# A change to a kernel

A Trainium2 kernel in Tile. Each change is traced through the code before it is run; then its result is given, and at the end why.

## The inputs

From the reference program:

~~~python
kernel_name = 'mk_hybrid_d1_jaxref_r8_52dbc0'
~~~

The reference program's inputs, by name, type and shape:

~~~text
L0_attn_a_x: float32 [4, 1024, 128]
L0_attn_a_Wq: float32 [128, 128]
L0_attn_a_Wk: float32 [128, 128]
L0_attn_a_Wv: float32 [128, 128]
L0_attn_a_Wo: float32 [128, 128]
L0_attn_b_ln_g: float32 [128]
L0_attn_b_ln_b: float32 [128]
L0_attn_b_W_in: float32 [128, 512]
L0_attn_b_conv_w: float32 [256, 4]
L0_attn_b_conv_b: float32 [256]
L0_attn_b_W_xp: float32 [256, 40]
L0_attn_b_W_dt: float32 [8, 256]
L0_attn_b_b_dt: float32 [256]
L0_attn_b_A_log: float32 [256, 16]
L0_attn_b_D_param: float32 [256]
L0_attn_b_W_out: float32 [256, 128]
L0_attn_b_res_scale: float32 [1]
L0_ffn_k0: bool [256, 512]
L0_ffn_k1: bool [512, 512]
L0_ffn_k2: bool [512, 128]
L0_ffn_s0: float32 []
L0_ffn_s1: float32 []
L0_ffn_s2: float32 []
~~~

## The kernel

This version passes the check below. Parts that the changes do not touch are left out, as marked.

~~~python
from contextlib import ExitStack, contextmanager
from itertools import chain
import concourse.bass as bass
import concourse.tile as tile
from concourse import bass_utils, mybir
from concourse._compat import with_exitstack
F32 = mybir.dt.float32
BF16 = mybir.dt.bfloat16
I32 = mybir.dt.int32
U8 = mybir.dt.uint8
F32R = mybir.dt.float32r
AF = mybir.ActivationFunctionType
ALU = mybir.AluOpType
AX = mybir.AxisListType
PSUM = bass.MemoryType.PSUM
P = 128
B, T, C = 4, 1024, 128
NP = B // 2
R = 64
NT = T // R
H, HD = 16, 8
W = 32
# ... lines 23 to 25 left out
FF = 512
E, N, DC, DR = 256, 16, 4, 8
NH = E // P
CH = 512
@with_exitstack
def hybrid_kernel(ctx: ExitStack, tc: tile.TileContext, x, Wq, Wk, Wv, Wo, ln_g, ln_b, W_in, conv_w,
# ... lines 32 to 34 left out
    class InOrder:
        def __init__(self, engine):
            self.engine = engine
# ... lines 38 to 42 left out
    ve, te, sc, gp = (InOrder(e) for e in (nc.vector, nc.tensor, nc.scalar, nc.gpsimd))
    const = ctx.enter_context(tc.tile_pool(name="const", bufs=1))
    xpool = ctx.enter_context(tc.tile_pool(name="xpool", bufs=1))
    small = ctx.enter_context(tc.tile_pool(name="small", bufs=4))
    dram = ctx.enter_context(tc.tile_pool(name="dram", bufs=1, space=bass.MemoryType.DRAM))
    pools = []
    def bank(name):
        return pools[-1].tile([P, CH], F32, tag="ps", name=name)
    @contextmanager
    def banks(n):
        with tc.tile_pool(name=f"psum{len(pools)}", bufs=n, space=PSUM) as pool:
            pools.append(pool)
            yield
            pools.pop()
    xs = []
    for bp in range(NP):
# ... lines 59 to 61 left out
        for bp in range(NP):
# ... lines 63 to 69 left out
    ident = const.tile([P, P], F32, name="ident")
# ... lines 71 to 73 left out
    spread = const.tile([P, N, P], BF16, name="spread")
    def tables():
        with tc.tile_pool(name="setup", bufs=1) as setup:
# ... lines 77 to 104 left out
    def ln_stats(src, name):
        st = small.tile([P, 4, 6], F32, tag="st", name=f"st_{name}")
        mv = small.tile([P, 4, 2], F32, tag="mv", name=f"mv_{name}")
        for i in range(4):
            ve.bn_stats(st[:, i, :], src[:, i, :])
            ve.bn_aggr(mv[:, i, :], st[:, i, :])
        rs = small.tile([P, 4], F32, tag="rs", name=f"rs_{name}")
        gp.tensor_scalar_add(rs, mv[:, :, 1:2].rearrange("p m o -> p (m o)"), EPS)
        gp.tensor_tensor(rs, rs, minus_half, ALU.pow)
        return mv, rs
    def ln_apply(dst, src, stats, name):
        mv, rs = stats
        nm = small.tile([P, 4], F32, tag="nm", name=f"nm_{name}")
        ve.scalar_tensor_tensor(nm, mv[:, :, 0:1].rearrange("p m o -> p (m o)"), -1.0, rs, ALU.mult, ALU.mult)
        for i in range(4):
            sc.activation(dst[:, i, :], src[:, i, :], AF.Identity, bias=nm[:, i : i + 1], scale=rs[:, i : i + 1])
    def attention(actx):
        wp = actx.enter_context(tc.tile_pool(name="attw", bufs=1))
        ap2 = actx.enter_context(tc.tile_pool(name="att2", bufs=2))
# ... lines 124 to 126 left out
        tiles = [(bp, m) for bp in range(NP) for m in range(NT)]
# ... lines 128 to 143 left out
        gp.memset(kxs[1], 0.0)
        def weights_in():
            wt = spare("wt")
            for i in range(4):
                te.transpose(wt[:, i * C : (i + 1) * C], wsrc[i], ident)
            sc.copy(wqkv.rearrange("p i c -> p (i c)"), wt[:, : 3 * C])
            sc.copy(woT, wt[:, 3 * C :])
        rs = wp.tile([P, NP, NT], F32, name="rs_a")
        nm = wp.tile([P, NP, NT], F32, name="nm_a")
        def stats(bp, c):
            ms = slice(4 * c, 4 * c + 4)
            st = small.tile([P, 4, 6], F32, tag="sta", name=f"sta{bp}_{c}", bufs=2)
            mv = small.tile([P, 4, 2], F32, tag="mva", name=f"mva{bp}_{c}", bufs=2)
            for i in range(4):
                ve.bn_stats(st[:, i, :], xs[bp][:, 4 * c + i, :])
                ve.bn_aggr(mv[:, i, :], st[:, i, :])
            sd = small.tile([P, 4], F32, tag="sda", name=f"sda{bp}_{c}", bufs=2)
            sc.activation(sd, mv[:, :, 1:2].rearrange("p m o -> p (m o)"), AF.Sqrt, bias=eps_t)
            ve.reciprocal(rs[:, bp, ms], sd)
            ve.scalar_tensor_tensor(
                nm[:, bp, ms], mv[:, :, 0:1].rearrange("p m o -> p (m o)"), -1.0, rs[:, bp, ms], ALU.mult, ALU.mult
            )
        kv = [ap2.tile([P, NT, 2 * C], F32, name=f"kv{bp}", tag="kv") for bp in range(NP)]
        vS = [ap2.tile([P, C, NT], F32, name=f"vS{bp}", tag="vS") for bp in range(NP)]
        prep = {}
        def prep_steps(cc):
            bp, c = divmod(cc, NT // 4)
            xn = ap2.tile([P, 4, C], F32, name=f"xn{cc}", tag="xn")
            for i in range(4):
                m = 4 * c + i
                sc.activation(
                    xn[:, i, :], xs[bp][:, m, :], AF.Identity, bias=nm[:, bp, m : m + 1], scale=rs[:, bp, m : m + 1]
                )
            tp = spare(f"tp{cc}")
            for i in range(4):
                te.transpose(tp[:, i * P : (i + 1) * P], xn[:, i, :], ident)
            yield
            xnT = ap2.tile([P, CH], F32, name=f"xnT{cc}", tag="xnT")
            sc.copy(xnT, tp)
            pq, pk = spare(f"pq{cc}"), spare(f"pk{cc}")
            te.matmul(pq, wqkv[:, 0, :], xnT, start=True, stop=True)
            te.matmul(pk, wqkv[:, 1, :], xnT, start=True, stop=True)
            def project(i):
                pn = spare(f"pn{cc}_{i}")
                te.matmul(
                    pn[:, : 3 * C], xnT[:, i * P : (i + 1) * P], wqkv.rearrange("p i c -> p (i c)"),
# ... lines 190 to 192 left out
            qs = ap2.tile([P, 4, C], F32, name=f"qs{cc}", tag="qs")
            def keep_rows(i, pn):
                m = 4 * c + i
                sc.copy(qs[:, i], pn[:, :C])
                sc.copy(kv[bp][:, m], pn[:, C : 3 * C])
                sc.copy(vS[bp][:, :, m], pn[:, 2 * C : 3 * C])
            yield
            qT = ap3.tile([P, CH], F32, name=f"qT{cc}", tag="qT")
            sc.copy(qT, pq)
            kT = ap2.tile([P, CH], F32, name=f"kT{cc}", tag="kT")
            sc.copy(kT, pk)
            kx = kxs[cc % 2]
            for h in range(H):
                rows = slice(h * HD, (h + 1) * HD)
                nc.sync.dma_start(kx[rows, :, h % HB, :], kT[rows, :].rearrange("p (t x) -> p t x", t=4))
            for i0 in (0, 2):
                pn = project(i0), project(i0 + 1)
                yield
                keep_rows(i0, pn[0])
                keep_rows(i0 + 1, pn[1])
            vd = dram.tile([4, P, C], F32, name=f"vd{cc}")
            nc.sync.dma_start(vd.rearrange("t p c -> p t c"), kv[bp][:, 4 * c : 4 * c + 4, C:])
            vr = ap2.tile([P, 16, C], F32, name=f"vr{cc}", tag="vr")
# ... lines 216 to 220 left out
        S, E, rdens, win, prods, prodv, ew, psum, outs = ({} for _ in range(9))
        def scores(i):
            bp, m = tiles[i]
            qT, kx, _, _ = prep[i // 4]
# ... lines 225 to 227 left out
            for g in range(4):
                rows = slice(g * W, (g + 1) * W)
                for hf in range(2):
                    ch = slice(hf * 64, hf * 64 + 64)
                    heads = slice(hf * HB, (hf + 1) * HB)
                    q = qT[ch, q0 + g * W : q0 + (g + 1) * W]
                    te.matmul(
                        ps[rows, heads, 0, :], q, kx[ch, i % 4, :, g * W : (g + 1) * W], start=True, stop=True
                    )
                    if g % 2:
                        before = kx[ch, i % 4, :, (g - 1) * W : g * W]
                    elif m:
                        before = before_tile[ch, :, (g + 1) * W : (g + 2) * W]
                    else:
                        continue
                    te.matmul(ps[rows, heads, 1, :], q, before, start=True, stop=True)
            S[i] = ap2.tile([P, H, W + NT], F32, name=f"S{i}", tag="S")
            sc.copy(S[i][:, :, :W], ps[:, :, 0, :])
        def product(i):
            bp, m = tiles[i]
            if m:
                prods[i] = ap3.tile([P, NT - 1, C], F32, name=f"prod{i}", tag="prod")
                gp.tensor_tensor(
                    prods[i][:, :m], kv[bp][:, :m, :C],
                    prep[i // 4][2][:, i % 4 : i % 4 + 1, :].to_broadcast([P, m, C]), ALU.mult,
                )
        def softmax_scores(i):
            bp, m = tiles[i]
            n = W + m
            ps, s = psum.pop(("s", i)), S[i]
            if m:
                ve.copy_predicated(
                    s[:, :, :W], prev_mask.unsqueeze(1).to_broadcast([P, H, W]), ps[:, :, 1, :]
                )
                ve.tensor_reduce(
                    s[:, :, W:n].rearrange("p h m -> p m h"),
                    prods.pop(i)[:, :m].rearrange("p m (h d) -> p m h d", h=H), AX.X, ALU.add,
                )
            else:
                for g in range(4):
                    rows = slice(g * W, (g + 1) * W)
                    data = ps[rows, :, 1, :] if g % 2 else neg[rows].unsqueeze(2).to_broadcast([W, H, W])
                    ve.copy_predicated(
                        s[rows, :, :W], prev_mask[rows].unsqueeze(1).to_broadcast([W, H, W]), data
# ... lines 272 to 274 left out
            ve.tensor_tensor(s[:, :, :n], s[:, :, :n], mx.unsqueeze(2).to_broadcast([P, H, n]), ALU.subtract)
        def softmax_exp(i):
            n = W + tiles[i][1]
            E[i] = ap2.tile([P, H, W + NT], F32, name=f"E{i}", tag="E")
            sc.activation(E[i][:, :, :n], S.pop(i)[:, :, :n], AF.Exp, scale=SCALE)
        def softmax_sum(i):
            bp, m = tiles[i]
            n = W + m
            den = small.tile([P, H], F32, name=f"den{i}", tag="den")
            ve.tensor_reduce(den, E[i][:, :, :n], AX.X, ALU.add)
            rdens[i] = small.tile([P, H], F32, name=f"rden{i}", tag="rden")
            ve.reciprocal(rdens[i], den)
        def normalise(i):
            bp, m = tiles[i]
            n = W + m
            rden = rdens.pop(i)
            win[i] = ap2.tile([P, H, W], F32, name=f"ew{i}", tag="ew")
            gp.tensor_tensor(win[i], E[i][:, :, :W], rden.unsqueeze(2).to_broadcast([P, H, W]), ALU.mult)
            if m:
                er = E[i][:, :, W:n]
                gp.tensor_tensor(er, er, rden.unsqueeze(2).to_broadcast([P, H, m]), ALU.mult)
                prodv[i] = ap3.tile([P, C, NT - 1], F32, name=f"prodv{i}", tag="prod")
                gp.tensor_tensor(
                    prodv[i][:, :, :m].rearrange("p (h d) m -> p h d m", h=H),
                    vS[bp][:, :, :m].rearrange("p (h d) m -> p h d m", h=H),
                    er.unsqueeze(2).to_broadcast([P, H, HD, m]), ALU.mult,
                )
            del E[i]
        def weights(i):
            pt = spare(f"pt{i}")
            e = win.pop(i).rearrange("p h k -> p (h k)")
            for j in range(4):
                te.transpose(pt[:, j * P : (j + 1) * P], e[:, j * P : (j + 1) * P], ident)
            pt3 = pt.rearrange("p (a q) -> p a q", q=W)
            eo = ap2.tile([P, 16, W], F32, name=f"eo{i}", tag="eo")
            ve.tensor_tensor(eo, pt3, own_t.unsqueeze(1).to_broadcast([P, 16, W]), ALU.mult)
            ep = ap2.tile([P, 16, W], F32, name=f"ep{i}", tag="ep")
            if long(i):
                ve.tensor_tensor(ep, pt3, prev_t.unsqueeze(1).to_broadcast([P, 16, W]), ALU.mult)
            else:
                sc.copy(ep.rearrange("p a q -> p (a q)"), pt)
            ew[i] = eo, ep
        def long(i):
            return tiles[i][1] >= NT // 2
        def weights_before(i):
            if not long(i):
                eo, ep = ew[i]
                gp.tensor_sub(ep, ep, eo)
        def strided(i):
            bp, m = tiles[i]
            if m:
                outs[i] = ap2.tile([P, C], F32, name=f"or{i}", tag="or")
                ve.tensor_reduce(outs[i], prodv.pop(i)[:, :, :m], AX.X, ALU.add)
        def spread_values(i):
            vr = prep[i // 4][3]
            for a in range(4):
                rows = slice(a * W, (a + 1) * W)
                src = vr[rows, i % 4 * 4 : i % 4 * 4 + 4].rearrange("k g (j a d) -> k (g j) a d", j=4, d=HD)
                dst = vbs[i % 4][rows].rearrange("k g (j a d) -> k (g j) a d", j=4, d=HD)
                sc.copy(dst[:, :, a], src[:, :, a])
        def values(i):
            bp, m = tiles[i]
            eo, ep = (t.rearrange("p (j g) q -> p j g q", g=4) for t in ew.pop(i))
            vb, before = vbs[i % 4], vbs[(i - 1) % 4]
            pa = spare(f"pa{i}").rearrange("p (g j q) -> p g j q", g=4, j=4)
            for g in range(4):
                te.matmul(pa[:, g], vb[:, g], eo[:, :, g], start=g == 0, stop=False, skip_group_check=True)
            for g in range(4):
                if g % 2 or m:
                    te.matmul(
                        pa[:, g], vb[:, g - 1] if g % 2 else before[:, g + 1], ep[:, :, g],
# ... lines 346 to 348 left out
            for j in range(4):
                rows = slice(j * W, (j + 1) * W)
                sc.copy(oT[rows].rearrange("c (g q) -> c g q", g=4), pa[rows, :, j])
            orT = None
            if m:
                pot = spare(f"pot{i}")
                te.transpose(pot[:, :P], outs.pop(i), ident)
                orT = ap2.tile([P, P], F32, name=f"orT{i}", tag="orT")
                sc.copy(orT, pot[:, :P])
            outs[i] = oT, orT
        def project_out(i):
            bp, m = tiles[i]
            oT, orT = outs.pop(i)
            py = outs[i] = spare(f"py{i}")[:, :C]
            te.matmul(py, oT, woT, start=True, stop=orT is None)
            if orT is not None:
                te.matmul(py, orT, woT, start=False, stop=True)
        def residual(i):
            bp, m = tiles[i]
            ve.tensor_add(xs[bp][:, m, :], xs[bp][:, m, :], outs.pop(i))
        LEAD = 6
        preps = {}
        last = len(tiles)
        for i in range(-LEAD, last + 4):
            def at(k, stage):
                if 0 <= i + k < last:
                    stage(i + k)
            cc, step = divmod(i + LEAD, 4)
            if i < 0 and i + LEAD < NT // 4:
                for bp in range(NP):
                    stats(bp, i + LEAD)
# ... lines 380 to 386 left out
            at(-4, residual)
            at(-3, values)
            at(0, softmax_scores)
            at(1, scores)
            if step == 0 and cc < last // 4:
                preps[cc] = prep_steps(cc)
            for k in list(preps):
                next(preps[k], None)
            at(-2, spread_values)
            at(0, softmax_exp)
            at(-2, strided)
            at(-2, weights_before)
    with ExitStack() as actx:
        keep.append(True)
# ... lines 401 to 422 stand in the diff
                if w.may():
                    w.run()
    fw = ctx.enter_context(tc.tile_pool(name="ffnw", bufs=1))
    fx = ctx.enter_context(tc.tile_pool(name="ffnx", bufs=2))
    with tc.tile_pool(name="kload", bufs=1) as kl:
        k0s = kl.tile([P, 2, FF], U8, name="k0s")
        nc.gpsimd.dma_start(k0s, k0.rearrange("(i p) f -> p i f", p=P))
        k1s = kl.tile([P, 4, FF], U8, name="k1s")
        nc.gpsimd.dma_start(k1s, k1.rearrange("(i p) f -> p i f", p=P))
        k2s = kl.tile([P, 4, C], U8, name="k2s")
        nc.gpsimd.dma_start(k2s, k2.rearrange("(i p) f -> p i f", p=P))
        scal = fw.tile([P, 4], F32, name="scal")
        for i, s in enumerate((s0, s1, s2, res_scale)):
            nc.gpsimd.dma_start(scal[:, i : i + 1], s.partition_broadcast(P))
# ... lines 437 to 439 left out
        ve.tensor_single_scalar(below, scal[:, 0:2], 0.0, op=ALU.is_lt)
        ve.tensor_sub(sign, sign, below)
        total = fw.tile([P, 1], F32, name="total")
        ve.tensor_mul(below, scal[:, 0:2], sign)
        ve.tensor_scalar_mul(below, below, 2.0)
        ve.tensor_mul(total, below[:, 0:1], below[:, 1:2])
        ve.tensor_mul(total, total, scal[:, 2:3])
        twice = fw.tile([P, 2], F32, name="twice")
        ve.tensor_scalar_mul(twice, sign, 2.0)
        w0 = fw.tile([P, FF], F32R, name="w0")
        diff = kl.tile([P, FF], F32, name="diff")
        ve.tensor_sub(diff, k0s[:, 0], k0s[:, 1])
        ve.tensor_scalar_mul(w0, diff, twice[:, 0:1])
        w1 = fw.tile([P, 4, FF], F32R, name="w1")
# ... lines 454 to 538 stand in the diff
        return t
    g_t, b_t = vec("ln_g", ln_g, 1), vec("ln_b", ln_b, 1)
    cb_t, bdt_t, dp_t = vec("cb", conv_b, NH), vec("bdt", b_dt, NH), vec("dp", D_param, NH)
    w_in = mw.tile([P, 2 * E], F32, name="w_in")
    nc.sync.dma_start(w_in, W_in)
    cw = mw.tile([P, NH, DC], F32, name="cw")
    nc.gpsimd.dma_start(cw, conv_w.rearrange("(h p) k -> p h k", p=P))
    w_xp = mw.tile([P, NH, 6 * N + DR], F32, name="w_xp")
    xp = W_xp.rearrange("(h p) r -> p h r", p=P)
    for i in range(3):
        nc.gpsimd.dma_start(w_xp[:, :, 2 * N * i : 2 * N * (i + 1)], xp[:, :, DR:])
    nc.gpsimd.dma_start(w_xp[:, :, 6 * N :], xp[:, :, :DR])
    w_dt = mw.tile([6 * N + DR, E], F32, name="w_dt")
    nc.gpsimd.dma_start(w_dt[6 * N :, :], W_dt)
    a_t = mw.tile([P, NH, N], F32, name="a_t")
    nc.gpsimd.dma_start(a_t, A_log.rearrange("(h p) n -> p h n", p=P))
    sc.activation(a_t, a_t, AF.Exp)
    ve.tensor_scalar_mul(a_t, a_t, -1.0)
    w_out = mw.tile([P, NH, C], F32, name="w_out")
    nc.sync.dma_start(w_out, W_out.rearrange("(h p) c -> p h c", p=P))
    conv_d = mw.tile([P, NH, DC, P], F32, name="conv_d")
    skip_d = mw.tile([P, NH, P], F32, name="skip_d")
    for h in range(NH):
# ... lines 562 to 821 stand in the diff
        "L0_attn_b_W_out", "L0_attn_b_res_scale", "L0_ffn_k0", "L0_ffn_k1", "L0_ffn_k2",
        "L0_ffn_s0", "L0_ffn_s1", "L0_ffn_s2"]
def kernel(**inputs):
    import numpy as np
    import concourse.bacc as bacc
    nc = bacc.Bacc("TRN2", target_bir_lowering=False, num_devices=1)
    arrays, args = {}, []
    for name in _INS:
        a = np.ascontiguousarray(inputs[name])
        if a.ndim == 0:
            a = a.reshape(1)
        arrays[f"in_{name}_dram"] = a
        args.append(nc.dram_tensor(f"in_{name}_dram", a.shape, mybir.dt.from_np(a.dtype), kind="ExternalInput").ap())
    args.append(nc.dram_tensor("out_0_dram", (B, T, C), F32, kind="ExternalOutput").ap())
# ... lines 836 to 839 left out
~~~

## The check

Each version is built for the chip and then run in the instruction-level simulator with its race detector on. The run must end, and the outputs must be finite and agree with the reference within bounds. A version can fail by a data race, a semaphore race, a deadlock, NaN or inf, wrong values, a read of memory that it has not written, or a refusal by the build. The simulator fills memory that was never written with NaN and refuses most reads of bytes that still belong to an earlier tile. Tile gives a tile its slot at its first write; tiles of one tag take their slots in the order in which the code first writes them, while other ready work may be reordered; a deadlock over slots is found when the kernel is built.

## Change 1, to the kernel above

~~~diff
--- before.py
+++ after.py
@@ -401,22 +401,19 @@
         attention(actx)
         keep.clear()
     class Piece:
-        def __init__(self, banks=0, evict=False, same=False, ready=None):
-            self.banks, self.evict, self.same, self.ready = banks, evict, same, ready
-    FILL, FILL2, EVICT, NEXT, SAME = Piece(1), Piece(2), Piece(evict=True), Piece(), Piece(same=True)
+        def __init__(self, banks=0, us=0.0, evict=False, same=False, ready=None):
+            self.banks, self.us, self.evict, self.same, self.ready = banks, us, evict, same, ready
+    EVICT, NEXT, SAME = Piece(evict=True), Piece(), Piece(same=True)
+    def fill(us, banks=1):
+        return Piece(banks, us)
     class Work:
-        def __init__(self, pieces, length, first, last):
-            self.pieces, self.length, self.first, self.last = pieces, length, first, last
-            self.done, self.turn = 0, None
+        def __init__(self, pieces):
+            self.pieces = pieces
             self.next = next(pieces, None)
         def run(self):
-            if not self.next.evict:
-                self.done += 1
             self.next = next(self.pieces, None)
         def may(self):
             return self.next is not None and (self.next.ready is None or self.next.ready())
-        def due(self, i):
-            return self.done < self.length * (i + 1 - self.first) / (self.last + 1 - self.first)
     def weave(*works):
         while any(w.next for w in works):
             for w in works:
@@ -454,85 +451,82 @@
         ve.tensor_scalar(w1, k1s, twice[:, 1:2], sign[:, 1:2], ALU.mult, ALU.subtract)
         w2 = fw.tile([P, 4, C], F32R, name="w2")
         ve.tensor_scalar(w2, k2s, 2.0, -1.0, ALU.mult, ALU.add)
-    fed = {}
-    MLP_PIECES = (NT // 4) * 10
-    NORM_PIECES = (NT // 4) * 5
-    PRE_PIECES = 2 * 14
-    OUT_PIECES = NT // 4
-    def mlp(bp, tag, store, hp=None):
+    fed = set()
+    CT = NT // 4
+    HALF = CT // 2
+    def mlp(bp, c, tag, split, pool, store=False):
         xt = xs[bp]
-        parts = 1 if hp is None else 2
-        kind = F32 if hp is None else F32R
+        parts = 2 if split else 1
+        kind = F32R if split else F32
         def wt(w):
-            return w.bitcast(F32) if hp is None else w
+            return w if split else w.bitcast(F32)
         def evict(dst, src, relu):
             if relu:
                 sc.activation(dst[:, 0], src, AF.Relu)
             else:
                 sc.copy(dst[:, 0], src)
-            if hp is not None:
+            if split:
                 high = dst[:, 0].bitcast(F32)
                 if relu:
                     ve.scalar_tensor_tensor(dst[:, 1], src, 0.0, high, ALU.max, ALU.subtract)
                 else:
                     ve.tensor_sub(dst[:, 1], src, high)
-        for c in range(NT // 4):
-            u = f"{tag}{bp}_{c}"
-            tiles = xt[:, 4 * c : 4 * c + 4, :]
-            yield NEXT
-            stats = ln_stats(tiles, f"f{u}")
-            yield NEXT
-            xn = fx.tile([P, 4, C], F32, name=f"fxn{u}", tag="fxn")
-            ln_apply(xn, tiles, stats, f"f{u}")
-            yield FILL
-            tp = bank(f"ftp{u}")
+        u = f"{tag}{bp}_{c}"
+        tiles = xt[:, 4 * c : 4 * c + 4, :]
+        yield NEXT
+        stats = ln_stats(tiles, f"f{u}")
+        yield NEXT
+        xn = fx.tile([P, 4, C], F32, name=f"fxn{u}", tag="fxn")
+        ln_apply(xn, tiles, stats, f"f{u}")
+        yield fill(1.2)
+        tp = bank(f"ftp{u}")
+        for i in range(4):
+            te.transpose(tp[:, i * P : (i + 1) * P], xn[:, i, :], ident)
+        yield EVICT
+        xnT = pool.tile([P, 2, CH], kind, name=f"fxnT{u}", tag="fxnT")
+        evict(xnT, tp, False)
+        h1 = pool.tile([P, 4, 2, CH], kind, name=f"h1{u}", tag="h1")
+        h2 = pool.tile([P, 4, CH], F32, name=f"h2{u}", tag="h2")
+        for f0 in (0, 2):
+            yield fill(1.0 if split else 1.8, 2)
+            pf = [bank(f"pf{u}_{f0 + f}") for f in range(2)]
+            for f in range(2):
+                w = wt(w0[:, (f0 + f) * P : (f0 + f + 1) * P])
+                for s in range(parts):
+                    te.matmul(pf[f], w, xnT[:, s], start=s == 0, stop=s == parts - 1)
+            yield EVICT
+            for f in range(2):
+                evict(h1[:, f0 + f], pf[f], True)
+        for f in range(4):
+            yield fill(2.0 if split else 3.5)
+            pg = bank(f"pg{u}_{f}")
             for i in range(4):
-                te.transpose(tp[:, i * P : (i + 1) * P], xn[:, i, :], ident)
+                w = wt(w1[:, i, f * P : (f + 1) * P])
+                for s in range(parts):
+                    te.matmul(pg, w, h1[:, i, s], start=i + s == 0, stop=i == 3 and s == parts - 1)
             yield EVICT
-            xnT = (hp or f2).tile([P, parts, CH], kind, name=f"fxnT{u}", tag="fxnT")
-            evict(xnT, tp, False)
-            h1 = (hp or f1).tile([P, 4, parts, CH], kind, name=f"h1{u}", tag="h1")
-            h2 = (hp or f1).tile([P, 4, parts, CH], kind, name=f"h2{u}", tag="h2")
-            for f0 in (0, 2):
-                yield FILL2
-                pf = [bank(f"pf{u}_{f0 + f}") for f in range(2)]
-                for f in range(2):
-                    w = wt(w0[:, (f0 + f) * P : (f0 + f + 1) * P])
-                    for s in range(parts):
-                        te.matmul(pf[f], w, xnT[:, s], start=s == 0, stop=s == parts - 1)
-                yield EVICT
-                for f in range(2):
-                    evict(h1[:, f0 + f], pf[f], True)
+            sc.activation(h2[:, f], pg, AF.Relu)
+        yield fill(3.9)
+        po = bank(f"pfo{u}")
+        for i in range(4):
             for f in range(4):
-                yield FILL
-                pg = bank(f"pg{u}_{f}")
-                for i in range(4):
-                    w = wt(w1[:, i, f * P : (f + 1) * P])
-                    for s in range(parts):
-                        te.matmul(pg, w, h1[:, i, s], start=i + s == 0, stop=i == 3 and s == parts - 1)
-                yield EVICT
-                evict(h2[:, f], pg, True)
-            yield FILL
-            po = bank(f"pfo{u}")
-            for i in range(4):
-                for f in range(4):
-                    for s in range(parts):
-                        te.matmul(
-                            po[:, i * C : (i + 1) * C], h2[:, f, s, i * P : (i + 1) * P], wt(w2[:, f]),
-                            start=f + s == 0, stop=f == 3 and s == parts - 1,
-                        )
-            yield EVICT
-            xc = tiles.rearrange("p m c -> p (m c)")
-            ve.scalar_tensor_tensor(xc, po, total, xc, ALU.mult, ALU.add)
-            if store:
-                for b2 in range(2):
-                    nc.sync.dma_start(
-                        out[2 * bp + b2].rearrange("(m r) c -> r m c", r=R)[:, 4 * c : 4 * c + 4, :],
-                        xt[b2 * R : (b2 + 1) * R, 4 * c : 4 * c + 4, :],
-                    )
-            fed[tag, bp] = c + 1
+                te.matmul(
+                    po[:, i * C : (i + 1) * C], h2[:, f, i * P : (i + 1) * P], w2[:, f].bitcast(F32),
+                    start=f == 0, stop=f == 3,
+                )
+        yield EVICT
+        xc = tiles.rearrange("p m c -> p (m c)")
+        ve.scalar_tensor_tensor(xc, po, total, xc, ALU.mult, ALU.add)
+        if store:
+            for b2 in range(2):
+                nc.sync.dma_start(
+                    out[2 * bp + b2].rearrange("(m r) c -> r m c", r=R)[:, 4 * c : 4 * c + 4, :],
+                    xt[b2 * R : (b2 + 1) * R, 4 * c : 4 * c + 4, :],
+                )
+        fed.add((tag, bp, c))
     mw = ctx.enter_context(tc.tile_pool(name="mamw", bufs=1))
-    mn = ctx.enter_context(tc.tile_pool(name="mamn", bufs=1))
+    mn = ctx.enter_context(tc.tile_pool(name="mamn", bufs=2))
+    f1 = ctx.enter_context(tc.tile_pool(name="ffn1", bufs=1))
     def vec(name, src, n):
         t = mw.tile([P, n], F32, name=name)
         nc.gpsimd.dma_start(t, src.rearrange("(h p) -> p h", p=P))
@@ -562,260 +556,298 @@
         for k in range(DC):
             gp.tensor_scalar_mul(conv_d[:, h, k], ident, cw[:, h, k : k + 1])
         gp.tensor_scalar_mul(skip_d[:, h], ident, dp_t[:, h : h + 1])
-    def mamba_norm(bp):
-        xnT = mn.tile([P, 2, T], F32, name=f"mxnT{bp}", tag="mxnT")
-        mamba_in[bp] = xnT
-        for c in range(NT // 4):
-            u = f"{bp}_{c}"
-            tiles = xs[bp][:, 4 * c : 4 * c + 4, :]
-            yield Piece(ready=lambda c=c: fed.get(("a", bp), 0) > c)
-            stats = ln_stats(tiles, f"z{u}")
+    tails = [mw.tile([P, NH, DC - 1], F32, name=f"tail{b2}") for b2 in range(2)]
+    carry = [mw.tile([P, NH, N], F32, name=f"carry{b2}") for b2 in range(2)]
+    parts_in_order = [(b, f) for bp in range(NP) for f in range(2) for b in (2 * bp, 2 * bp + 1)]
+    order_of = {k: i for i, k in enumerate(parts_in_order)}
+    PAIRS = N // 2
+    units = [(b, f, h, j) for b, f in parts_in_order for h in range(NH) for j in range(PAIRS)]
+    PER = NH * PAIRS
+    mamba_in, mamba_pre, prepared = {}, {}, set()
+    now = [0]
+    def mamba_norm(bp, c):
+        u = f"{bp}_{c}"
+        f = c // HALF
+        tiles = xs[bp][:, 4 * c : 4 * c + 4, :]
+        before = order_of[2 * bp, f] - 4
+        yield Piece(
+            ready=lambda: ("a", bp, c) in fed and (before < 0 or parts_in_order[before + 1] in prepared)
+        )
+        stats = ln_stats(tiles, f"z{u}")
+        yield NEXT
+        z = fx.tile([P, 4, C], F32, name=f"z{u}", tag="z")
+        ln_apply(z, tiles, stats, f"z{u}")
+        gp.tensor_add(tiles, tiles, z)
+        yield NEXT
+        stats = ln_stats(z, f"n{u}")
+        yield NEXT
+        xn = fx.tile([P, 4, C], F32, name=f"mxn{u}", tag="fxn")
+        ln_apply(xn, z, stats, f"n{u}")
+        if c % HALF == 0:
+            mamba_in[bp, f] = mn.tile([P, 2, CH], F32, name=f"mxnT{bp}_{f}", tag="mxnT")
+        yield fill(1.2)
+        tp = bank(f"mtp{u}")
+        for i in range(4):
+            te.transpose(tp[:, i * P : (i + 1) * P], xn[:, i, :], ident)
+        yield EVICT
+        t0 = c % HALF * 4 * R
+        ve.tensor_scalar(
+            mamba_in[bp, f][:, :, t0 : t0 + 4 * R].rearrange("p b (m r) -> p m b r", r=R),
+            tp.rearrange("p (m b r) -> p m b r", b=2, r=R), g_t, b_t, ALU.mult, ALU.add,
+        )
+        fed.add(("n", bp, c))
+    def mamba_pre_half(b, f):
+        bp, b2, k = b // 2, b % 2, order_of[b, f]
+        yield Piece(
+            ready=lambda: all(("n", bp, c) in fed for c in range(f * HALF, (f + 1) * HALF))
+            and (k < 2 or now[0] >= (k - 1) * PER + 3)
+            and (k < 3 or ("o", *parts_in_order[k - 3]) in fed),
+            same=True,
+        )
+        v = f"{b}_{f}"
+        xnT = mamba_in[bp, f][:, b2, :]
+        u = m1.tile([P, NH, CH + DC - 1], F32, name=f"u{v}", tag="zu")
+        gate = m2.tile([P, NH, CH], F32, name=f"gate{v}", tag="gate", bufs=3)
+        u2 = m2.tile([P, NH, CH], F32, name=f"u2{v}", tag="u2")
+        dt = m2.tile([P, NH, CH], F32, name=f"dt{v}", tag="dt")
+        du = m2.tile([P, NH, CH], F32, name=f"du{v}", tag="du")
+        bc = m2.tile([6 * N, CH], BF16, name=f"bc{v}", tag="bc")
+        bd = dram.tile([N, CH], F32, name=f"bd{v}")
+        dtl = m1.tile([6 * N + DR, CH], F32, name=f"dtl{v}", tag="dtl")
+        mamba_pre[b, f] = gate, u2, dt, du, bc, bd
+        if f:
+            gp.tensor_copy(u[:, :, : DC - 1], tails[b2])
+        else:
+            gp.memset(u[:, :, : DC - 1], 0.0)
+        yield fill(1.8, 2)
+        pu = [bank(f"pu{v}_{h}") for h in range(NH)]
+        for h in range(NH):
+            te.matmul(pu[h], w_in[:, h * P : (h + 1) * P], xnT, start=True, stop=True)
+        yield EVICT
+        for h in range(NH):
+            sc.copy(u[:, h, DC - 1 :], pu[h])
+        if f == 0:
+            gp.tensor_copy(tails[b2], u[:, :, CH:])
+        yield fill(1.8, 2)
+        pz = [bank(f"pz{v}_{h}") for h in range(NH)]
+        for h in range(NH):
+            te.matmul(pz[h], w_in[:, E + h * P : E + (h + 1) * P], xnT, start=True, stop=True)
+        yield EVICT
+        for h in range(NH):
+            sc.activation(gate[:, h], pz[h], AF.Silu)
+        for h in range(NH):
+            yield fill(3.5)
+            pc = bank(f"pc{v}_{h}")
+            for k in range(DC):
+                te.matmul(pc, conv_d[:, h, k], u[:, h, k : k + CH], start=k == 0, stop=k == DC - 1)
+            yield EVICT
+            sc.activation(u2[:, h], pc, AF.Silu, bias=cb_t[:, h : h + 1])
+        yield fill(1.8)
+        px = bank(f"px{v}")
+        for h in range(NH):
+            te.matmul(px[: 6 * N + DR], w_xp[:, h], u2[:, h], start=h == 0, stop=h == NH - 1)
+        yield EVICT
+        sc.copy(bc, px[: 6 * N])
+        sc.copy(dtl[6 * N :], px[6 * N : 6 * N + DR])
+        sc.copy(dtl[:N], px[:N])
+        nc.sync.dma_start(bd, dtl[:N])
+        res = m1.tile([P, CH], F32, name=f"res{v}", tag="res")
+        ve.tensor_sub(res[: 4 * N], px[: 4 * N], bc[: 4 * N])
+        yield SAME
+        ve.tensor_copy(bc[: 4 * N], res[: 4 * N])
+        ve.tensor_sub(res[: 2 * N], res[: 2 * N], bc[: 2 * N])
+        ve.tensor_copy(bc[: 2 * N], res[: 2 * N])
+        yield fill(1.8, 2)
+        pd = [bank(f"pd{v}_{h}") for h in range(NH)]
+        for h in range(NH):
+            te.matmul(pd[h], w_dt[6 * N :, h * P : (h + 1) * P], dtl[6 * N :], start=True, stop=True)
+        yield EVICT
+        e = m1.tile([P, NH, CH], F32, name=f"e{v}", tag="e")
+        for h in range(NH):
+            sc.activation(e[:, h], pd[h], AF.Abs, bias=bdt_t[:, h : h + 1])
+            ve.tensor_scalar(dt[:, h], pd[h], bdt_t[:, h : h + 1], 0.0, ALU.add, ALU.max)
+        sc.activation(e, e, AF.Exp, scale=-1.0)
+        yield NEXT
+        w = m1.tile([P, NH, CH], F32, name=f"w{v}", tag="w")
+        ve.tensor_scalar_add(w, e, 1.0)
+        flat = [t.rearrange("p h t -> p (h t)") for t in (e, w)]
+        ve.scalar_tensor_tensor(flat[0], flat[1], 1.0, flat[0], ALU.subtract, ALU.subtract)
+        yield NEXT
+        sc.activation(w, w, AF.Ln)
+        for h in range(NH):
             yield NEXT
-            z = fx.tile([P, 4, C], F32, name=f"z{u}", tag="z")
-            ln_apply(z, tiles, stats, f"z{u}")
-            gp.tensor_add(tiles, tiles, z)
+            gp.tensor_sub(w[:, h], w[:, h], e[:, h])
+            gp.tensor_add(dt[:, h], dt[:, h], w[:, h])
             yield NEXT
-            stats = ln_stats(z, f"n{u}")
-            yield NEXT
-            xn = fx.tile([P, 4, C], F32, name=f"mxn{u}", tag="fxn")
-            ln_apply(xn, z, stats, f"n{u}")
-            yield FILL
-            tp = bank(f"mtp{u}")
+            gp.tensor_mul(du[:, h], dt[:, h], u2[:, h])
+        prepared.add((b, f))
+    def mamba_out(b, f):
+        yield Piece(ready=lambda: ("g", b, f) in fed, same=True)
+        xt, gate = xs[b // 2], mamba_pre[b, f][0]
+        rows = slice((b % 2) * R, (b % 2 + 1) * R)
+        for q in range(HALF):
+            yield fill(2.2)
+            po = bank(f"pmo{b}_{f}{q}")
             for i in range(4):
-                te.transpose(tp[:, i * P : (i + 1) * P], xn[:, i, :], ident)
-            yield EVICT
-            ve.tensor_scalar(
-                xnT[:, :, c * 4 * R : (c + 1) * 4 * R].rearrange("p b (m r) -> p m b r", r=R),
-                tp.rearrange("p (m b r) -> p m b r", b=2, r=R), g_t, b_t, ALU.mult, ALU.add,
-            )
-            fed["n", bp] = c + 1
-    chunks = [slice(c * CH, (c + 1) * CH) for c in range(T // CH)]
-    mamba_in, mamba_pre, prepared = {}, {}, set()
-    def mamba_pre_batch(b):
-        yield Piece(ready=lambda: fed.get(("n", b // 2), 0) >= NT // 8, same=True)
-        xnT = mamba_in[b // 2][:, b % 2, :]
-        u = m1.tile([P, NH, T + DC - 1], F32, name=f"u{b}", tag="zu")
-        gate = m2.tile([P, NH, T], F32, name=f"gate{b}", tag="gate")
-        u2 = [m2.tile([P, T], F32, name=f"u2{b}_{h}", tag="u2", bufs=3) for h in range(NH)]
-        dt = m2.tile([P, NH, T], F32, name=f"dt{b}", tag="dt")
-        du = m2.tile([P, NH, T], F32, name=f"du{b}", tag="du")
-        bc = m2.tile([6 * N, T], BF16, name=f"bc{b}", tag="bc")
-        bd = dram.tile([N, T], F32, name=f"bd{b}")
-        dtl = m1.tile([6 * N + DR, T], F32, name=f"dtl{b}", tag="dtl")
-        mamba_pre[b] = gate, u2, dt, du, bc, bd
-        gp.memset(u[:, :, : DC - 1], 0.0)
-        for c, cols in enumerate(chunks):
-            yield Piece(2, ready=lambda c=c: fed.get(("n", b // 2), 0) >= (c + 1) * NT // 8)
-            pu = [bank(f"pu{b}_{h}{c}") for h in range(NH)]
-            for h in range(NH):
-                te.matmul(pu[h], w_in[:, h * P : (h + 1) * P], xnT[:, cols], start=True, stop=True)
-            yield EVICT
-            for h in range(NH):
-                sc.copy(u[:, h, DC - 1 + c * CH : DC - 1 + (c + 1) * CH], pu[h])
-            yield FILL2
-            pz = [bank(f"pz{b}_{h}{c}") for h in range(NH)]
-            for h in range(NH):
-                te.matmul(pz[h], w_in[:, E + h * P : E + (h + 1) * P], xnT[:, cols], start=True, stop=True)
-            yield EVICT
-            for h in range(NH):
-                sc.activation(gate[:, h, cols], pz[h], AF.Silu)
-            for h in range(NH):
-                yield FILL
-                pc = bank(f"pc{b}_{h}{c}")
-                for k in range(DC):
-                    te.matmul(
-                        pc, conv_d[:, h, k], u[:, h, k + c * CH : k + (c + 1) * CH], start=k == 0, stop=k == DC - 1
-                    )
-                yield EVICT
-                sc.activation(u2[h][:, cols], pc, AF.Silu, bias=cb_t[:, h : h + 1])
-            yield FILL
-            px = bank(f"px{b}_{c}")
-            for h in range(NH):
-                te.matmul(px[: 6 * N + DR], w_xp[:, h], u2[h][:, cols], start=h == 0, stop=h == NH - 1)
-            yield EVICT
-            sc.copy(bc[:, cols], px[: 6 * N])
-            sc.copy(dtl[6 * N :, cols], px[6 * N : 6 * N + DR])
-            sc.copy(dtl[:N, cols], px[:N])
-            nc.sync.dma_start(bd[:, cols], dtl[:N, cols])
-            res = m1.tile([P, CH], F32, name=f"res{b}_{c}", tag="res")
-            ve.tensor_sub(res[: 4 * N], px[: 4 * N], bc[: 4 * N, cols])
-            yield SAME
-            ve.tensor_copy(bc[: 4 * N, cols], res[: 4 * N])
-            ve.tensor_sub(res[: 2 * N], res[: 2 * N], bc[: 2 * N, cols])
-            ve.tensor_copy(bc[: 2 * N, cols], res[: 2 * N])
-            yield FILL2
-            pd = [bank(f"pd{b}_{h}{c}") for h in range(NH)]
-            for h in range(NH):
-                te.matmul(
-                    pd[h], w_dt[6 * N :, h * P : (h + 1) * P], dtl[6 * N :, cols], start=True, stop=True
-                )
-            yield EVICT
-            e = m1.tile([P, NH, CH], F32, name=f"e{b}_{c}", tag="e")
-            for h in range(NH):
-                sc.activation(e[:, h], pd[h], AF.Abs, bias=bdt_t[:, h : h + 1])
-                ve.tensor_scalar(dt[:, h, cols], pd[h], bdt_t[:, h : h + 1], 0.0, ALU.add, ALU.max)
-            sc.activation(e, e, AF.Exp, scale=-1.0)
-            yield NEXT
-            w = m1.tile([P, NH, CH], F32, name=f"w{b}_{c}", tag="w")
-            ve.tensor_scalar_add(w, e, 1.0)
-            flat = [t.rearrange("p h t -> p (h t)") for t in (e, w)]
-            ve.scalar_tensor_tensor(flat[0], flat[1], 1.0, flat[0], ALU.subtract, ALU.subtract)
-            yield NEXT
-            sc.activation(w, w, AF.Ln)
-            for h in range(NH):
-                yield NEXT
-                gp.tensor_sub(w[:, h], w[:, h], e[:, h])
-                gp.tensor_add(dt[:, h, cols], dt[:, h, cols], w[:, h])
-                yield NEXT
-                gp.tensor_mul(du[:, h, cols], dt[:, h, cols], u2[h][:, cols])
-        prepared.add(b)
-    def mamba_out(b):
-        xt, gate = xs[b // 2], mamba_pre[b][0]
-        rows = slice((b % 2) * R, (b % 2 + 1) * R)
-        for q in range(NT // 4):
-            yield FILL
-            po = bank(f"pmo{b}_{q}")
-            for i in range(4):
-                m = 4 * q + i
+                t0 = (4 * q + i) * R
                 for h in range(NH):
                     te.matmul(
-                        po[rows, i * C : (i + 1) * C], gate[:, h, m * R : (m + 1) * R], w_out[:, h],
+                        po[rows, i * C : (i + 1) * C], gate[:, h, t0 : t0 + R], w_out[:, h],
                         start=h == 0, stop=h == NH - 1,
                     )
             yield EVICT
-            xc = xt[rows, 4 * q : 4 * q + 4, :].rearrange("p m c -> p (m c)")
+            c = f * HALF + q
+            xc = xt[rows, 4 * c : 4 * c + 4, :].rearrange("p m c -> p (m c)")
             ve.scalar_tensor_tensor(xc, po[rows, :], scal[rows, 3:4], xc, ALU.mult, ALU.add)
-            fed["o", b] = q + 1
-    states = [(b, h, n) for b in range(B) for h in range(NH) for n in range(N)]
-    PER = NH * N
+        fed.add(("o", b, f))
     def scans(wide, other, ready):
         bss, dbs, das, hss, pcs = {}, {}, {}, {}, {}
         py = {}
+        last = len(units) - 1
         def load_b(i):
-            if i < len(states):
-                b, _, n = states[i]
-                ready(b)
-                bss[i] = m2.tile([P, T], F32, name=f"bs{i}", tag="bs", bufs=3)
-                nc.sync.dma_start(bss[i], mamba_pre[b][5][n, :].partition_broadcast(P))
+            if i <= last:
+                b, f, _, j = units[i]
+                ready(b, f)
+                bss[i] = m2.tile([P, 2, CH], F32, name=f"bs{i}", tag="bs", bufs=3)
+                nc.sync.dma_start(bss[i], mamba_pre[b, f][5][2 * j : 2 * j + 2, :].partition_broadcast(P))
         def drive(i):
-            if i < len(states):
-                b, h, n = states[i]
-                dbs[i] = m2.tile([P, T], F32, name=f"db{i}", tag="db", bufs=3)
-                gp.tensor_tensor(dbs[i], mamba_pre[b][3][:, h], bss.pop(i), ALU.mult)
-        def decay(i):
-            if i < len(states):
-                b, h, n = states[i]
-                das[i] = wide.tile([P, T], F32, name=f"da{i}", tag="da")
-                sc.activation(das[i], mamba_pre[b][2][:, h], AF.Exp, scale=a_t[:, h, n : n + 1])
-        def pair(i):
-            if 0 <= i < len(states):
-                gp.tensor_add(hss[i + 1], hss[i + 1], hss.pop(i))
+            if i <= last:
+                b, f, h, _ = units[i]
+                dbs[i] = m2.tile([P, 2, CH], F32, name=f"db{i}", tag="db", bufs=3)
+                gp.tensor_tensor(
+                    dbs[i], mamba_pre[b, f][3][:, h].unsqueeze(1).to_broadcast([P, 2, CH]), bss.pop(i), ALU.mult
+                )
+        def decay(i, k):
+            if i <= last:
+                b, f, h, j = units[i]
+                n = 2 * j + k
+                das[i, k] = wide.tile([P, CH], F32, name=f"da{i}_{k}", tag="da", bufs=2)
+                sc.activation(das[i, k], mamba_pre[b, f][2][:, h], AF.Exp, scale=a_t[:, h, n : n + 1])
+        def fold(i):
+            if 0 <= i <= last:
+                gp.tensor_add(hss[i][:, 0], hss[i][:, 0], hss[i][:, 1])
         def total(i):
-            if i < 0:
+            if not 0 <= i <= last:
                 return
-            b, h, n = states[i]
-            if n == 1:
-                py[b, h] = wide.tile([P, T], F32, name=f"pys{b}_{h}", tag="pys")
-                for cols in chunks:
-                    te.matmul(py[b, h][:, cols], skip_d[:, h], mamba_pre[b][1][h][:, cols], start=True, stop=False)
-            hs = hss.pop(i)
-            for cols in chunks:
-                te.matmul(py[b, h][:, cols], ident, hs[:, cols], start=False, stop=n == N - 1)
+            b, f, h, j = units[i]
+            if j == 0:
+                py[b, f, h] = wide.tile([P, CH], F32, name=f"pys{b}_{f}{h}", tag="pys")
+                te.matmul(py[b, f, h], skip_d[:, h], mamba_pre[b, f][1][:, h], start=True, stop=False)
+            te.matmul(py[b, f, h], ident, hss.pop(i)[:, 0], start=False, stop=j == PAIRS - 1)
         def gated(i):
-            if i >= 0 and states[i][2] == N - 1:
-                b, h, _ = states[i]
-                gate = mamba_pre[b][0]
-                ve.tensor_mul(gate[:, h], gate[:, h], py.pop((b, h)))
+            if not 0 <= i <= last:
+                return
+            b, f, h, j = units[i]
+            if j == PAIRS - 1:
+                gate = mamba_pre[b, f][0]
+                ve.tensor_mul(gate[:, h], gate[:, h], py.pop((b, f, h)))
+                if h == NH - 1:
+                    fed.add(("g", b, f))
         for i in range(3):
             load_b(i)
         for i in range(2):
             drive(i)
-        decay(0)
-        for i, (b, h, n) in enumerate(states):
+        for k in range(2):
+            decay(0, k)
+        for i, (b, f, h, j) in enumerate(units):
+            now[0] = i
             load_b(i + 3)
             drive(i + 2)
-            if n % 2 == 0:
-                pair(i - 2)
-            hss[i] = m2.tile([P, T], F32, name=f"hs{i}", tag="hs", bufs=4)
-            ve.tensor_tensor_scan(hss[i], das.pop(i), dbs.pop(i), 0.0, ALU.mult, ALU.add)
-            pc = wide.tile([P, T], F32, name=f"pcc{i}", tag="pcc")
-            for cols in chunks:
-                te.matmul(pc[:, cols], spread[: 6 * N, n, :], mamba_pre[b][4][:, cols], start=True, stop=True)
-            if n % 2:
-                total(i - 2)
-            other(i, False)
-            decay(i + 1)
-            ve.tensor_tensor(hss[i], hss[i], pc, ALU.mult)
-            gated(i - 2)
-            other(i, True)
-        pair(len(states) - 2)
-        total(len(states) - 1)
-        gated(len(states) - 1)
+            fold(i - 1)
+            hs = hss[i] = m2.tile([P, 2, CH], F32, name=f"hs{i}", tag="hs", bufs=4)
+            db = dbs.pop(i)
+            for k in range(2):
+                n = 2 * j + k
+                first = carry[b % 2][:, h, n : n + 1] if f else 0.0
+                ve.tensor_tensor_scan(hs[:, k], das.pop((i, k)), db[:, k], first, ALU.mult, ALU.add)
+            if f == 0:
+                ve.tensor_copy(carry[b % 2][:, h, 2 * j : 2 * j + 2].unsqueeze(2), hs[:, :, CH - 1 :])
+            pc = wide.tile([P, 2, CH], F32, name=f"pcc{i}", tag="pcc")
+            for k in range(2):
+                te.matmul(
+                    pc[:, k], spread[: 6 * N, 2 * j + k, :], mamba_pre[b, f][4], start=True, stop=True
+                )
+            evictions()
+            for k in range(2):
+                decay(i + 1, k)
+            pieces(0.5)
+            ve.tensor_tensor(hs, hs, pc, ALU.mult)
+            gated(i - 3)
+            total(i - 2)
+            evictions()
+            pieces(0.5)
+        fold(last)
+        for i in (last - 1, last):
+            gated(i - 1)
+            total(i)
+        gated(last)
+    SPARE = 3
+    RATE = 3.0
     works = []
+    owed = [0.0]
     def evictions():
         for w in works:
             while w.next is not None and w.next.evict:
                 w.run()
-    def pieces(i, paced=True):
-        banks_left = 2
+    def pieces(share, forced=False):
+        owed[0] = min(owed[0] + share * RATE, RATE)
+        left = SPARE
         for w in works:
             moved = False
-            while w.may() and not w.next.evict and w.next.banks <= banks_left and not (paced and not w.due(i)):
-                if moved and not w.next.same:
+            while w.may() and not w.next.evict and w.next.banks <= left:
+                if (moved and not w.next.same) or (w.next.us and owed[0] <= 0 and not forced):
                     break
-                banks_left -= w.next.banks
+                left -= w.next.banks
+                owed[0] -= w.next.us
                 w.run()
                 moved = True
-        works[:] = [w for w in works if w.next is not None]
-    def ready(b):
-        while b not in prepared:
+    def ready(b, f):
+        while (b, f) not in prepared:
             evictions()
-            pieces(0, paced=False)
-    def other(i, late):
-        if not late:
-            evictions()
-            return
-        b, h, n = states[i]
-        if h == 0 and n == 1 and b:
-            works.insert(0, Work(mamba_out(b - 1), OUT_PIECES, i, i + 3))
-            if b == 2:
-                works.extend([
-                    Work(mamba_pre_batch(3), PRE_PIECES, i, 3 * PER - 6),
-                    Work(late_mlp(), MLP_PIECES, i + 4, 4 * PER - 2),
-                ])
-        pieces(i)
-    def late_mlp():
-        yield Piece(ready=lambda: fed.get(("o", 1), 0) == NT // 4, same=True)
-        yield from mlp(0, "b", True)
-    with banks(8), tc.tile_pool(name="half", bufs=2) as hp:
-        first = Work(mlp(0, "a", False, hp), 0, 0, 0)
-        norm = Work(mamba_norm(0), 0, 0, 0)
-        weave(first, norm)
+            pieces(0.0, forced=True)
+    def stream(*kinds):
+        for k in kinds:
+            yield from k
+    def late(bp, c, split, pool=f1):
+        f = c // HALF
+        yield Piece(ready=lambda: all(("o", b, f) in fed for b in (2 * bp, 2 * bp + 1)), same=True)
+        yield from mlp(bp, c, "b", split, pool, bp == 1)
     work = ExitStack()
     m1 = work.enter_context(tc.tile_pool(name="mam1", bufs=1))
     m2 = work.enter_context(tc.tile_pool(name="mam2", bufs=2))
-    f1 = work.enter_context(tc.tile_pool(name="ffn1", bufs=1))
-    f2 = work.enter_context(tc.tile_pool(name="ffn2", bufs=2))
+    first_half = range(HALF)
+    second_half = range(HALF, CT)
     with banks(8):
-        weave(Work(mamba_pre_batch(0), 0, 0, 0))
-    with banks(2), tc.tile_pool(name="wide", bufs=1, space=PSUM) as wide:
+        weave(
+            Work(stream(*(mlp(0, c, "a", True, f1) for c in first_half))),
+            Work(stream(*(mamba_norm(0, c) for c in first_half))),
+            Work(mamba_pre_half(*parts_in_order[0])),
+        )
+    with banks(SPARE), tc.tile_pool(name="wide", bufs=1, space=PSUM) as wide:
         keep.append(True)
         works.extend([
-            Work(mamba_pre_batch(1), PRE_PIECES, 0, PER - 6),
-            Work(mlp(1, "a", False), MLP_PIECES, 0, PER + 8),
-            Work(mamba_norm(1), NORM_PIECES, -1, 0),
-            Work(mamba_pre_batch(2), PRE_PIECES, PER - 2, 2 * PER - 5),
+            Work(stream(*(mamba_pre_half(*k) for k in parts_in_order[1:]))),
+            Work(stream(*(mamba_norm(0, c) for c in second_half), *(mamba_norm(1, c) for c in range(CT)))),
+            Work(stream(*(mamba_out(*k) for k in parts_in_order[:-1]))),
+            Work(stream(
+                *(mlp(0, c, "a", True, f1) for c in second_half),
+                *(mlp(1, c, "a", False, f1) for c in first_half),
+                *(late(0, c, False) for c in first_half),
+                *(mlp(1, c, "a", False, f1) for c in second_half),
+                *(late(0, c, False) for c in second_half),
+                *(late(1, c, True) for c in first_half),
+            )),
         ])
-        scans(wide, other, ready)
-        while works:
+        scans(wide, None, ready)
+        while any(w.next for w in works):
             evictions()
-            pieces(0, paced=False)
+            pieces(0.0, forced=True)
         keep.clear()
     with banks(8):
-        weave(Work(mamba_out(B - 1), 0, 0, 0))
-    work.close()
-    with banks(8), tc.tile_pool(name="half", bufs=2) as hp:
-        weave(Work(mlp(1, "b", True, hp), 0, 0, 0))
+        weave(Work(mamba_out(*parts_in_order[-1])))
+        work.close()
+        with tc.tile_pool(name="ffn_last", bufs=HALF) as pool:
+            weave(*(Work(late(1, c, True, pool)) for c in second_half))
 _INS = ["L0_attn_a_x", "L0_attn_a_Wq", "L0_attn_a_Wk", "L0_attn_a_Wv", "L0_attn_a_Wo",
         "L0_attn_b_ln_g", "L0_attn_b_ln_b", "L0_attn_b_W_in", "L0_attn_b_conv_w", "L0_attn_b_conv_b",
         "L0_attn_b_W_xp", "L0_attn_b_W_dt", "L0_attn_b_b_dt", "L0_attn_b_A_log", "L0_attn_b_D_param",
~~~

### Trace

1. The diff, hunk by hunk.
   - `Piece` gains `us`. `Work` loses its pacing fields.
   - `mlp` now handles one chunk `c`, with `split`, `pool` and `store=False`. Tags are `fxnT`, `h1`, `h2`; `h2` is plain F32. `fed` becomes a set. `mn` has 2 bufs and `f1` moves outward.
   - `tails` and `carry` are added. Mamba runs on (batch, half) parts of 512 columns, and units are pairs of states.
   - `scans` uses `bs`, `db`, `hs` of `[P, 2, CH]`, `da` with 2 PSUM bufs, `pcc` and `pys`.
   - `pieces`, `ready`, `stream`, `late` and the closing schedule are rewritten, with `SPARE = 3`.

2. PSUM space. In the scan phase `ps` holds 3 banks, `da` 2 × 1, `pys` 1 and `pcc` 2 (4096 bytes). The total is 8, exactly what a partition has. Each matmul output is at most 512 fp32, within one bank.

3. SBUF space, main phase, in KiB:
   - `m2`: gate 12, u2 8, dt 8, du 8, bc 2, bs 12, db 12, hs 16, about 78.
   - `m1`: about 16. `f1`: 4 + 16 + 8 = 28. `mn`: 8. `fx`: 8. `mw`: about 11. `fw`: about 12.
   - `xs`: 16. `spread`: 4.
   
   The visible sum is about 182, well below about 208 usable. `ffn_last` takes 56 after `work.close()` frees about 94.

4. Do the bank slots block? `pieces` starts with `left = SPARE`, every call in the scan follows an `evictions()`, and each fill stops at its EVICT. At most 3 banks are therefore pending, and their readers are written before the next fills. The forced loop in `ready` also evicts first. This closes.

5. Scan slots.
   - Trip 0 loads `bs3` and drives `db2` while `db0` and `db1` are live: 3 slots. The next `db` is written after scan 0.
   - `hs0` is multiplied at trip 0, folded at trip 1 by `fold(i - 1)`, and summed at trip 2 by `total(i - 2)`. `hs4` comes at trip 4, and 4 slots suffice.
   - `da` for i+1 is written after both scans of i popped theirs.
   - At trip 10, `gated(7)` reads the finished `pys`, then `total(8)` first writes the next one. This is the right order for one slot.
   - At the end (`last` = 127), trip 127 does `gated(124)` and `total(125)`. The tail does `gated(125)`, `total(126)`, `gated(126)`, `total(127)`, `gated(127)`. None is lost.

6. Is `carry` right? For half 0 the copy takes `hs[:, :, CH - 1 :]`, shape `[P, 2, 1]`, before the multiply by `pc`. Part order is (0,0),(1,0),(0,1),(1,1),(2,0) and so on. `carry[0]` is written in part 0, read in part 2 and rewritten in part 4. Both are VectorE accesses with Tile's dependencies. The scan reads `das` from PSUM and `db` from SBUF, so only one tensor input is in PSUM. The initial value is an fp32 `[P, 1]` operand.

7. `tails`: `u` is 515 wide and `u[:, :, CH:]` is columns 512 to 514, three values, as `DC - 1` asks. Part 0 writes, part 2 reads, part 4 rewrites. All are GpSimd accesses of whole partitions, ordered by Tile.

8. Can readiness stall? Parts number k = 0..7 and PER = 16.
   - Part k is first needed at trip 16k − 3, and its gate opens at 16(k − 1) + 3. For k = 2 that is 19 against 29.
   - The gate buffer needs `("o", part k-3)`. For k = 6, part 3 is marked "g" at trip 66 and the need comes at 93.
   - Norm of pair 1, half 1 has `before` = 2, so it needs part 3 prepared, which happens by trip 45.
   - Its MLP comes after `late(0, c)` of the first half. That needs outputs of parts 0 and 1, which can be had from trip 34.
   
   No cycle appears. `mxnT` slots are reused only after both consumers of the old tile were written.

9. Indices in `mamba_out`: `t0` reaches (4·1 + 3)·64 = 448, ending at 512. `c = f * HALF + q` covers 0..3. `mamba_norm` writes columns 0..255 and 256..511 of each half tile. Both cover their tiles.

10. B rows: `bd` is `[16, 512]`, written whole from `dtl[:N]`. `load_b` takes rows 2j and 2j + 1, up to 15, giving `[P, 2, CH]`. Writer and shape agree.

11. MLP operands: the unsplit path writes only `[:, 0]` of `xnT` and `h1`, and `range(parts)` with 1 reads only that. `h2` is fp32 and meets `w2[:, f].bitcast(F32)`. No unwritten half is read.

12. Who writes `out`? The only printed store is under `if store:` in `mlp`. Its default is `store=False`. All "a" calls leave it False, which is right. The "b" calls go through `yield from mlp(bp, c, "b", split, pool, bp == 1)`.
    - For `late(1, c, ...)` with c = 0..3, store is True. It writes `out[2]` and `out[3]`, 4 tiles at a time.
    - For `late(0, c, False)` with c = 0..3, the third argument is `split`, and store is `0 == 1`, so False. `xs[0]` is updated by `scalar_tensor_tensor` and never leaves SBUF.

13. Could another line store pair 0? The old code had `yield from mlp(0, "b", True)`, whose third argument was `store`, and that line is removed. The schedule from the scans to the end of the kernel body is printed and holds no other `dma_start` to `out`. After the last `late(0, ...)`, only work on pair 1 and its stores follows. The omitted early lines precede the final value of `xs[0]`, so they cannot supply it. `out[0]` and `out[1]`, half of the output tensor, stay unwritten.

14. Closing schedule: `work.close()` now runs inside `banks(8)`. SBUF and PSUM are separate spaces, and every use of `m1` and `m2` has been written by then. The `gate` of part 7 is last read by the `mamba_out` just woven. Whether the builder minds this closing order is not shown.

15. Weighing: slots, banks, readiness and carries close. The missing store is certain on every schedule. Memory never written holds NaN in the simulator, so the output for batches 0 and 1 should come back non-finite. Wrong finite values would need a zeroed output buffer, which nothing printed suggests. The forecast is NaN in the output.

Verdict before the run: it produces NaN or inf (chance of passing: 4 in 100).

### Result

The version produced NaN or inf.

~~~text
output 0 (4, 1024, 128): relative error nan (under 2e-2 is asked for); farthest at (0, 0, 0): nan for -10.068406105041504; 262144 of 524288 elements are not finite
~~~

## Trying a fix

Steps 12 and 13 found this fault: `late(0, c, False)` passes `bp == 1` as `store`, so pair 0 is never stored. The message's 262144 of 524288 non-finite elements are exactly batches 0 and 1, starting at (0, 0, 0). Every `late` call must store its own chunk.

~~~diff
--- before.py
+++ after.py
@@ -812,5 +812,5 @@
         f = c // HALF
         yield Piece(ready=lambda: all(("o", b, f) in fed for b in (2 * bp, 2 * bp + 1)), same=True)
-        yield from mlp(bp, c, "b", split, pool, bp == 1)
+        yield from mlp(bp, c, "b", split, pool, True)
     work = ExitStack()
     m1 = work.enter_context(tc.tile_pool(name="mam1", bufs=1))
~~~

Each of the eight `late` calls now stores its chunk after the last update of that chunk of `xs[bp]`, so the two pairs and four chunks cover all 524288 elements. The store reads the tile that `scalar_tensor_tensor` has just written, which Tile orders, and takes no new slot or bank. The non-finite count equals the missing half exactly, so batches 2 and 3 were finite. What remains is a value error that the NaN masked. Chance of passing: 93 in 100.

The patched version passed the check.

The pass confirms that the store flag was the only fault this check could see; it settles nothing about the chip. The patch cures the fault, adds no order beyond the stores themselves and leaves the rest of the change as it was. In the try, "starting at (0, 0, 0)" misreads "farthest at (0, 0, 0)". "Every `late` call must store its own chunk" is too strong: a store of `xs[0]` after its last update would also supply `out`.

## Why change 1 failed

The deciding rule is in the check's description: memory never written holds NaN. Before the change, `yield from mlp(0, "b", True)` and `mlp(1, "b", True, hp)` passed `store` as a plain `True`, so both pairs reached `out`.

On a chip no instruction would write the final result of batches 0 and 1 either. Those regions would keep whatever they held before; what they would read as was not run.

The trace in hindsight. The forecast was right, for the right cause. Step 12 decided it by evaluating `bp == 1` for each `late` call, and step 13 closed the search for another store. Both hold.

The failing run settles step 15's doubt about a zeroed output buffer: 262144 elements are not finite. The patched version keeps `work.close()` inside `banks(8)` and passed, so step 14's doubt about the closing order is settled for the build. Step 13's claim about the omitted early lines was argued from order, since they precede the final value of `xs[0]`. Step 3's total was over visible tiles only, and the finished run confirms that the space sufficed.

To carry over. When a change splits a loop into per-chunk calls and computes a `store` flag from an index, evaluate the flag for every call and check that the stores still cover each batch of the output.
